# Grid attention with residual, then local 5x5 attention and output projection

A Trainium2 kernel in raw Bass, and a series of changes to it. Each change is traced through the code, then its result is given.

The kernel holds eight image pairs across 128 partitions and first runs batch-normalised grid attention over 64 units of eight 49-pixel grids each, with Pool adding the result back into `xs`. The sync queue stores the sum to DRAM, widens it with zero borders and reloads it as haloed strips into `xs_halves` and `xv`, which overlay the first phase's buffers in `arena`. For each of eight heads, DVE and Pool form score and value products in small rings, PE sums them into PSUM banks, and ACT scales pixels, copies scores, takes exponentials and evicts sums. DVE takes the maximum and the reciprocal of the softmax, and the halves go out to `attn_dram` before the final projection. In the local attention every compute engine works through a fixed order of steps, `VECTOR_ORDER`, `POOL_ORDER` or a list from `merge_orders`, and counted semaphores order the engines against each other.

## The inputs

The reference program's inputs, by name, type and shape:

~~~text
x: float32 [16, 64, 56, 56]
L0_conv_bn_gamma: float32 [64]
L0_conv_bn_beta: float32 [64]
L0_conv_bn_mean: float32 [64]
L0_conv_bn_var: float32 [64]
L0_conv_qk_w: float32 [128, 64]
L0_conv_v_w: float32 [64, 64]
L1_conv_w_out: float32 [64, 64]
L1_conv_b_out: float32 [64]
~~~

## The kernel

This version passes the check below. Parts that the changes do not touch are left out, as marked.

~~~python
from contextlib import ExitStack
import concourse.bass as bass
from concourse import mybir
F32 = mybir.dt.float32
ALU = mybir.AluOpType
ACT = mybir.ActivationFunctionType
AX_X = mybir.AxisListType.X
P = 128
B, C, H, W = 16, 64, 56, 56
HW = H * W
BP = B // 2
BANK = 512
WS = 7
NI = H // WS
S = WS * WS
SP = 64
ELT = 4 * S
UT = 2 * ELT
HEADS_R = 8
HEADS_T = HEADS_R // 2
UNITS = BP * NI
VW = 48
ATT_SCALE = 16 ** -0.5
BN_EPS = 1e-6
GN_EPS = 1e-5
CHUNKS = 7
STATS_UNIT = 6
STATS_OF = [range(CHUNKS + (BP - 1) * CHUNKS * q // (4 * STATS_UNIT), CHUNKS + (BP - 1) * CHUNKS * (q + 1) // (4 * STATS_UNIT))
            for q in range(4 * STATS_UNIT)]
PEEL = STATS_UNIT + 1
PAIRS_OF_TURN = [slice(0, 1), slice(1, BP), slice(0, BP)]
KS = 5
R = 2
RG = 8
GR = H // RG
HR = GR + 2 * R
WP = W + 2 * R
HALO = HR * WP
RAW = HR * W
PIX = GR * W
LH = 8
HD = C // LH
NK = KS * KS
CH = HD // 2
TILE = CH * (GR + R) * W
HALF_PLANE = [(dy, dx) for dy in (2, 1) for dx in range(-2, 3)] + [(0, 2), (0, 1), (0, 0)]
ALL_SHIFTS = [(dy, dx) for dy in range(-2, 3) for dx in range(-2, 3)]
def slot_of(dy, dx):
    return (dy + R) * KS + dx + R
def mirrored_columns(dx):
    return max(0, dx), max(0, -dx), W - abs(dx)
S_TILES = len(HALF_PLANE)
GROUPS = 4
GROUP = P // GROUPS
STORES = 16 * GROUPS
CONSTS, ROOM = 2300, 50904
ROW = W + 2 * R
LINE = R * ROW + BP * H * ROW
ZEROS = LINE // 12
STRIP = GR * ROW
SPREADS = 16 * GROUPS * GROUPS
MAX_PARTS, SUB_PARTS = 4, KS
S_RING, V_RING = 3, 3
W_BANKS = 2
RECIPROCAL_AT = 5
SCALE_AT = [1, 3]
SHARE_AT = 10
POOL_SHARE = [[(16, 17), (21, 22)]] * (LH - 1) + [[range(18, NK), range(15, NK)]]
LATE = (LH - 1, 1)
def shape_of(t):
    return GR + HALF_PLANE[t][0], W
def t_dy(t):
    return HALF_PLANE[t][0]
def vector_order():
    order = [("score", 0, t, a) for t in range(S_TILES) for a in range(2)]
    for j in range(LH):
        order += [("max", j, m) for m in range(MAX_PARTS)] + [("sub", j, m) for m in range(SUB_PARTS)]
        own = [("value", j, half, k) for half in range(2) for k in range(NK) if k not in POOL_SHARE[j][half]]
        at = len(own) - RECIPROCAL_AT
        order += own[:at] + [("reciprocal", j)] + own[at:]
    return order + [("norm",) + LATE]
def pool_order():
    order = []
    for j in range(1, LH + 1):
        own = [[("value", j - 1, half, k) for k in POOL_SHARE[j - 1][half]] for half in range(2)]
        if j == LH:
            order += [("scale", j - 2, 0), ("scale", j - 2, 1)] + own[0] + own[1] + [("scale", LH - 1, 0)]
            break
        for n, (t, a) in enumerate((t, a) for t in range(S_TILES) for a in range(2)):
            if j > 1 and n in SCALE_AT:
                order.append(("scale", j - 2, SCALE_AT.index(n)))
            order.append(("score", j, t, a))
            if n >= SHARE_AT and (n - SHARE_AT) % 2 == 0:
                order += own[0][:1]
                own[0] = own[0][1:]
        order += own[1]
        assert not own[0]
    return order
VECTOR_ORDER, POOL_ORDER = vector_order(), pool_order()
RING_ORDER = VECTOR_ORDER[:2 * S_TILES] + [step for step in POOL_ORDER if step[0] != "scale"]
V_ORDER = [step for step in VECTOR_ORDER if step[0] == "value"]
RING_AT = {step: n for n, step in enumerate(RING_ORDER)}
V_AT = {step: n for n, step in enumerate(V_ORDER)}
AT_FIRST = [("s", 0, 0), ("s", 0, 1), ("s", 1, 0), ("s", 1, 1), ("v", 0, 0), ("v", 0, 1)]
LATER = [("s", j, a) for j in range(2, LH) for a in range(2)] + [("v", j, a) for j in range(1, LH) for a in range(2)]
GROUP_ORDER = [0, 2, 1, 3]
EARLY = len(GROUP_ORDER) // 2
def s_buf(j, a):
    return 2 * (j % 2) + a
def merge_orders():
    LOADING, FIRST_LOADS = 15.0, {("s", 0): 4.0, ("s", 1): 12.0, ("v", 0): 20.0}
    TIMES = {"max": 4.6, "sub": 2.25, "reciprocal": 2.65}
    engine_of, time_of, needs, lag_of = {}, {}, {}, {}
    todo = {"dve": list(VECTOR_ORDER), "pool": list(POOL_ORDER), "pe": [], "act": []}
    def add(eng, step, time, after, lag=0.1):
        engine_of[step], time_of[step], needs[step], lag_of[step] = eng, time, [a for a in after if a], lag
        if eng in ("pe", "act"):
            todo[eng].append(step)
    def last_of(j, half):
        return [s for s in V_ORDER + RING_ORDER if s[:3] == ("value", j, half)]
    for n, step in enumerate(RING_ORDER):
        kind, j = step[:2]
        freed = ("sum", RING_ORDER[n - S_RING]) if n >= S_RING else None
# ... lines 124 to 137 left out
    for j in range(LH):
        for m in range(MAX_PARTS):
            add("dve", ("max", j, m), TIMES["max"], [("copy", j, S_TILES - 1)])
        for m in range(SUB_PARTS):
            add("dve", ("sub", j, m), TIMES["sub"], [("max", j, MAX_PARTS - 1)])
            add("act", ("exp", j, m), 1.85, [("sub", j, m)])
        add("dve", ("reciprocal", j), TIMES["reciprocal"], [("total", j, SUB_PARTS - 1)])
        for half in range(2):
            summed = [("sum", s) for s in last_of(j, half)]
            if (j, half) == LATE:
                add("dve", ("norm", j, half), 1.85, summed + [("reciprocal", j)], 3.0)
                continue
            add("act", ("evict", j, half), 1.6, summed + [("scale", j - 1, half) if j else None], 0.1)
            add("pool", ("scale", j, half), 3.0, [("evict", j, half), ("reciprocal", j)], 5.0)
        for m in range(SUB_PARTS):
            add("pe", ("total", j, m), 3.4, [("exp", j, m), ("sub", j, SUB_PARTS - 1), ("total", j, m - 1) if m else None])
        cleared = [("total", j - 2, SUB_PARTS - 1)] if j >= 2 else [("pixels", "v", 0, 1, CH + 1)]
        if j >= 2:
            cleared += [("weight", n) for n, v in enumerate(V_ORDER) if v[1] == j - 2][-1:]
            cleared += [s for s in RING_ORDER if s[:2] == ("value", j - 2)][-1:]
        add("act", ("borders", j), 1.0, cleared)
        for t in range(S_TILES):
            rows, cols = shape_of(t)
            before = ("copy", j, t - 1) if t else ("copy", j - 1, S_TILES - 1) if j else None
            for a in range(2):
                n = RING_AT[("score", j, t, a)]
                add("pe", ("sum", ("score", j, t, a)), 0.2 + 1.67e-3 * rows * cols,
                    [("score", j, t, a), before, ("sum", RING_ORDER[n - 1]) if n else None], 0.6 if j else 0.1)
            add("act", ("copy", j, t), (1 if HALF_PLANE[t] == (0, 0) else 2) * 0.5,
                [("sum", ("score", j, t, 1)), ("borders", j)], 0.4 if j else 0.1)
    for j in range(LH):
        for half in range(2):
            before = ("evict", j, 0) if half else ("evict", j - 1, 1) if j else None
            steps = last_of(j, half)
            for s in steps:
                earlier = None
                if s in RING_AT and RING_AT[s] > 0:
                    earlier = ("sum", RING_ORDER[RING_AT[s] - 1])
                elif s in V_AT and V_AT[s]:
                    earlier = ("sum", V_ORDER[V_AT[s] - 1])
# ... lines 178 to 216 left out
ORDERS = merge_orders()
def build(nc, x, bn_gamma, bn_beta, bn_mean, bn_var, qk_w, v_w, w_out, b_out, out):
    x1_dram = nc.dram_tensor("x1_dram", (2 * C, BP, HW), F32).ap()
    x1_flat = nc.dram_tensor("x1_wide_dram", (1, 2 * C * LINE + R * ROW), F32).ap()
    x1_lines = x1_flat[0:1, 0:2 * C * LINE].rearrange("o (p n) -> p (o n)", p=2 * C)
    x1_wide = x1_lines[:, R * ROW:].rearrange("p (bp h w) -> p bp h w", bp=BP, h=H)
    attn_dram = nc.dram_tensor("attn_dram", (2, C, BP, RG, PIX), F32).ap()
# ... lines 224 to 226 left out
    with ExitStack() as ctx:
        def sem(name):
            return ctx.enter_context(nc.semaphore(name))
        consts = ctx.enter_context(nc.sbuf_tensor("consts", [P, CONSTS], F32))
        arena = ctx.enter_context(nc.sbuf_tensor("arena", [P, ROOM], F32))
        PS = ctx.enter_context(nc.psum_tensor("PS", [P, 8, BANK], F32))
        used = [0, 0]
        def const(n):
            used[0] += n
            assert used[0] <= CONSTS
            return consts[:, used[0] - n:used[0]]
        def room(n):
            used[1] += n
            assert used[1] <= ROOM, used[1]
            return arena[:, used[1] - n:used[1]]
# ... lines 242 to 276 left out
        rden = [room(HEADS_R) for _ in range(2)]
        o_tok = [room(2 * 2 * 2 * C).rearrange("p (e u b c) -> p e u b c", b=2, e=2, u=2) for _ in range(2)]
        res = [room(UT) for _ in range(2)]
        zeros = room(ZEROS)
        used[1] = 0
        xs_halves = [room(GROUPS * HALO).rearrange("p (g h w) -> p g h w", g=GROUPS, h=HR) for _ in range(4)]
        sc = [room(NK * PIX).rearrange("p (k n) -> p k n", k=NK)]
        early_pairs = used[1] // HW
        ring = [room(TILE) for _ in range(S_RING)]
        xv = room(HD * HALO).rearrange("p (c h w) -> p c h w", c=HD, h=HR)
        sc.append(room(NK * PIX).rearrange("p (k n) -> p k n", k=NK))
        v_tiles = [room(CH * PIX) for _ in range(V_RING)]
        room(2)
        lden_of_rows = room(GROUPS * PIX).rearrange("p (i n) -> p i n", i=GROUPS)
        o_loc = [room(CH * PIX).rearrange("p (c n) -> p c n", c=CH) for _ in range(2)]
        smax, lsum = PS[:, 1, 0:PIX], PS[:, 1, 0:PIX]
        used[1] = 0
        x1_in = [room(HW) for _ in range(BP)]
        at_in = [room(HW) for _ in range(BP)]
        x_loaded = [sem(f"x_loaded{i}") for i in range(BP)]
        par_loaded = sem("par_loaded")
        w_zeroed = sem("w_zeroed")
        masks_ready = sem("masks_ready")
        bufs_zeroed = sem("bufs_zeroed")
        w_transposed = sem("w_transposed")
        wT_ready = sem("wT_ready")
# ... lines 303 to 331 left out
        edges_stored = sem("edges_stored")
        zeros_ready = sem("zeros_ready")
        x1_stored = [sem(f"x1_stored{late}") for late in range(2)]
        x1_widened = [sem(f"x1_widened{late}") for late in range(2)]
        xs_early = [sem(f"xs_early{n}") for n in range(4)]
        xs_loaded = [sem(f"xs_loaded{n}") for n in range(4)]
        xv_loaded = [sem(f"xv_loaded{a}") for a in range(2)]
        pixels_scaled = sem("pixels_scaled")
        xs_ready = [sem(f"xs_ready{n}") for n in range(4)]
        xv_ready = [sem(f"xv_ready{a}") for a in range(2)]
        dve_score = sem("dve_score")
        pool_tile = sem("pool_tile")
        ring_summed = sem("ring_summed")
        sc_copied = sem("sc_copied")
        lmax_done = sem("lmax_done")
        lsub_done = sem("lsub_done")
        lexp_done = sem("lexp_done")
        total_done = sem("total_done")
        lden_done = sem("lden_done")
        lden_spread = sem("lden_spread")
        weight_placed = sem("weight_placed")
        v_made = sem("v_made")
        v_summed = sem("v_summed")
        evicted = sem("evicted")
        out_scaled = sem("out_scaled")
        out_norm = sem("out_norm")
        o_stored = [sem(f"o_stored{half}") for half in range(2)]
        x1_reloaded = [sem(f"x1_reloaded{i}") for i in range(BP)]
        attn_loaded = [sem(f"attn_loaded{i}") for i in range(BP)]
        fproj = sem("fproj")
        fin_ready = sem("fin_ready")
        out_stored = sem("out_stored")
        block = ctx.enter_context(nc.Block())
        def unit_pixels(u):
            off = (u // NI) * HW + (u % NI) * W
            first = arena[:, off:off + 1] if isinstance(u, int) else arena[:, bass.ds(off, 1)]
            return bass.AP(first.tensor, first.offset, [list(first.ap[0]), [1, NI], [NI * W, WS], [NI, WS]])
        def of_pair(t, u):
            return t[:, u // NI:u // NI + 1] if isinstance(u, int) else t[:, bass.ds(u // NI, 1)]
        def residue(buf, e, r):
            return buf[:, e * ELT + r:e * ELT + r + 4 * (SP - 1) + 1:4]
        def score_banks(k):
            first = 2 + 2 * (k % 2)
            return first, first + 1
        def by_tile(t):
            return t.rearrange("p (j i) -> p i j", i=2)
        def units(eng, unit, peel=1):
            for u in range(peel):
                unit(u, u % 2, u == 0, False)
            with eng.Fori(0, (UNITS - 1 - peel) // 2) as i:
                unit(peel + 2 * i, peel % 2, False, False)
                unit(peel + 1 + 2 * i, 1 - peel % 2, False, False)
            for u in range(peel + (UNITS - 1 - peel) // 2 * 2, UNITS):
                unit(u, u % 2, False, u == UNITS - 1)
        def await_ring_tile(eng, step):
            n = RING_AT[step]
            if n < 2 * S_TILES:
                eng.wait_ge(dve_score, n + 1)
            else:
                eng.wait_ge(pool_tile, n + 1 - 2 * S_TILES)
        def await_scores_made(eng, j, a):
            await_ring_tile(eng, ("score", j, S_TILES - 1, a))
        def await_half_made(eng, j, half):
            eng.wait_ge(v_made, 1 + max(n for n, step in enumerate(V_ORDER) if step[:3] == ("value", j, half)))
            if POOL_SHARE[j][half]:
                await_ring_tile(eng, ("value", j, half, POOL_SHARE[j][half][-1]))
        def await_half_summed(eng, j, half):
            eng.wait_ge(v_summed, 1 + max(n for n, step in enumerate(V_ORDER) if step[:3] == ("value", j, half)))
            if POOL_SHARE[j][half]:
                eng.wait_ge(ring_summed, 1 + RING_AT[("value", j, half, POOL_SHARE[j][half][-1])])
        def await_room_for_half(eng, j, half):
            if j:
                eng.wait_ge(o_stored[half], STORES * j)
        def score_operands(step):
# ... lines 406 to 408 left out
            X = xs_halves[s_buf(j, a)]
# ... lines 410 to 414 left out
        def shifted_values(half, k):
            dy, dx = ALL_SHIFTS[k]
            return xv[:, half * CH:(half + 1) * CH, R + dy:R + dy + GR, R + dx:R + dx + W]
        def over_channels(weight):
            return weight.rearrange("p (h w) -> p h w", w=W).unsqueeze(1).to_broadcast([P, CH, GR, W])
        def by_channel(tile):
            return tile.rearrange("p (c h w) -> p c h w", c=CH, h=GR)
        @block.sync
        def _(sp):
            sp.dma_start(xs[:, 0, :], x_rows[:, 0, :]).then_inc(x_loaded[0], 16)
            sp.wait_ge(w_zeroed, 1)
            for b2 in range(2):
                rows = slice(b2 * C, (b2 + 1) * C)
                sp.dma_start(w_nat[b2][:, rows], qk_w).then_inc(par_loaded, 16)
                sp.dma_start(w_nat[2][rows, rows], v_w).then_inc(par_loaded, 16)
                sp.dma_start(w_nat[3][rows, rows], w_out).then_inc(par_loaded, 16)
                for n, v in enumerate((bn_gamma, bn_beta, bn_mean, bn_var, b_out)):
                    sp.dma_start(par[rows, n:n + 1], v.rearrange("(c o) -> c o", o=1)).then_inc(par_loaded, 16)
            for bp in range(1, BP):
                sp.dma_start(xs[:, bp, :], x_rows[:, bp, :]).then_inc(x_loaded[bp], 16)
            sp.wait_ge(zeros_ready, 1)
            for n in range(0, LINE, ZEROS):
                sp.dma_start(x1_lines[:, n:n + ZEROS], zeros).then_inc(edges_stored, 16)
            sp.dma_start(x1_flat[0:1, 2 * C * LINE:], zeros[0:1, 0:R * ROW]).then_inc(edges_stored, 16)
            def store_x1(bp):
                sp.dma_start(x1_dram[:, bp, :], xs[:, bp, :]).then_inc(x1_stored[bp > BP // 2], 16)
            def widen_x1(u):
                sp.wait_ge(added, u + 1)
                bp, row = u // NI, u % NI
                src = xs[:, bp, :].rearrange("p (a i w) -> p a i w", i=NI, w=W)[:, :, row]
                dst = x1_wide[:, bp].rearrange("p (a i) w -> p a i w", i=NI)[:, :, row, R:R + W]
                sp.dma_start(dst, src).then_inc(x1_widened[bp > BP // 2], 16)
            def load_for_scores(j, a, g, loaded):
                off = (g // 2 * C + j * HD + a * CH) * LINE + BP // 2 * (g % 2) * H * ROW
                at = x1_flat[0:1, off:off + 1]
                src = bass.AP(at.tensor, at.offset, [[LINE, CH], [STRIP, GROUP], [1, HALO]])
                n = s_buf(j, a)
                sp.dma_start(xs_halves[n][:, g].rearrange("p h w -> p (h w)"), src).then_inc(loaded[n], 16)
            def load_for_values(j, a):
                for b2 in range(2):
                    off = (b2 * C + j * HD + a * CH) * LINE
                    at = x1_flat[0:1, off:off + 1]
                    src = bass.AP(at.tensor, at.offset, [[STRIP, C], [LINE, CH], [1, HALO]])
                    dst = xv[b2 * C:(b2 + 1) * C, a * CH:(a + 1) * CH].rearrange("p c h w -> p c (h w)")
                    sp.dma_start(dst, src).then_inc(xv_loaded[a], 16)
            def load(kind, j, a):
                if kind == "s":
                    await_scores_made(sp, j - 2, a)
                    for g in GROUP_ORDER:
                        load_for_scores(j, a, g, xs_loaded)
                else:
                    await_half_made(sp, j - 1, a)
                    load_for_values(j, a)
            def spread(j):
                sp.wait_ge(lden_done, j + 1)
                if j:
                    sp.wait_ge(out_scaled, 2 * j)
                for i in range(GROUPS):
                    for c in range(CH):
                        sp.dma_start(lden_of_rows[c * GROUP:(c + 1) * GROUP, i],
                                     lden[i * GROUP:(i + 1) * GROUP]).then_inc(lden_spread, 16)
            def store_half(j, half):
                if (j, half) == LATE:
                    sp.wait_ge(out_norm, 1)
                else:
                    sp.wait_ge(out_scaled, 2 * j + half + 1)
                for i in range(GROUPS):
                    b2, first = i * GROUP // C, i * GROUP % C
                    dst = attn_dram[b2, j * HD + half * CH:j * HD + half * CH + CH].rearrange("c bp rg n -> c (bp rg) n")
                    sp.dma_start(dst[:, first:first + GROUP], o_loc[half][:, i]).then_inc(o_stored[half], 16)
            sp.wait_ge(edges_stored, 16 * (LINE // ZEROS + 1))
            for bp in range(BP // 2 + 1):
# ... lines 487 to 497 left out
                for u in range(bp * NI, (bp + 1) * NI):
                    widen_x1(u)
                if bp < BP - 1:
                    store_x1(bp)
            sp.wait_ge(x1_widened[1], 16 * NI * (BP // 2 - 1))
            for j in range(2):
                for a in range(2):
                    for g in GROUP_ORDER[EARLY:]:
                        load_for_scores(j, a, g, xs_loaded)
                if j == 0:
                    store_x1(BP - 1)
                    for a in range(2):
                        sp.wait_ge(xs_loaded[s_buf(0, a)], 16 * EARLY)
            sp.wait_ge(x1_stats, UNITS)
            for a in range(2):
                load_for_values(0, a)
            sp.wait_ge(x1_stored[1], 16 * (BP // 2 - 1))
            def reload_x1(bp):
                sp.dma_start(x1_in[bp], x1_dram[:, bp, :]).then_inc(x1_reloaded[bp], 16)
            def reload_early():
                for a in range(2):
                    await_scores_made(sp, LH - 1, a)
                sp.wait_ge(total_done, LH - 1)
                sp.wait_ge(weight_placed, V_AT[V_ORDER[-1]] + 1 - sum(step[1] == LH - 1 for step in V_ORDER))
                for half in range(2):
                    await_half_made(sp, LH - 2, half)
                for bp in range(early_pairs):
                    reload_x1(bp)
# ... lines 526 to 534 left out
            for half in range(2):
                sp.wait_ge(o_stored[half], STORES * LH)
            for bp in range(BP):
                if bp >= early_pairs:
# ... lines 539 to 545 left out
        def _(pool):
# ... lines 547 to 552 left out
            nc.gpsimd.memset(edge_ones, 1.0)
            nc.gpsimd.memset(no_rows, 0.0).then_inc(no_rows_ready, 1)
            nc.gpsimd.memset(slot_mask, 1.0).then_inc(masks_ready, 1)
            pool.wait_ge(masks_ready, 1)
            nc.gpsimd.affine_select(out=ident, in_=ident, compare_op=ALU.not_equal, fill=1.0, base=0,
# ... lines 558 to 575 left out
                                        channel_multiplier=RG)
            nc.gpsimd.affine_select(out=groups, in_=groups, compare_op=ALU.is_ge, fill=0.0, base=1,
                                    pattern=[[2, C], [0, 2]], channel_multiplier=-1)
            nc.gpsimd.affine_select(out=slots, in_=slots, compare_op=ALU.is_ge, fill=0.0, base=15,
                                    pattern=[[16, 4], [64, 2]], channel_multiplier=-1).then_inc(masks_ready, 1)
            pool.wait_ge(masks_ready, 3)
            nc.gpsimd.tensor_tensor(head_mask, slots[:, :, 0], slots[:, :, 1], ALU.add)
            for u in range(2):
                for b2 in range(2):
                    nc.gpsimd.memset(qk_sb[u][b2][:, UT:UT + SP], 0.0)
                    nc.gpsimd.memset(v_bd[u][b2], 0.0)
                nc.gpsimd.memset(v_ch[u], 0.0)
            nc.gpsimd.memset(zeros, 0.0).then_inc(zeros_ready, 1)
            for q in probs:
                i = nc.gpsimd.memset(q, 0.0)
            i.then_inc(bufs_zeroed, 1)
            pool.wait_ge(bufs_zeroed, 1)
            for u in range(2):
                for e in range(2):
                    nc.gpsimd.memset(v_bd[u][e][0:SP, :, 32:33], 1.0)
                    i = nc.gpsimd.memset(v_bd[u][e][SP:P, :, 33:34], 1.0)
            i.then_inc(bufs_zeroed, 1)
            def expand_keys(k, up):
                b2, e = k // 2, k % 2
                for r in range(2):
                    keys = residue(qk_sb[up][b2], e, 2 + r)[:, 0:S]
                    i = nc.gpsimd.tensor_tensor(k_bd[k][:, r], keys.unsqueeze(1).to_broadcast([P, HEADS_T, S]),
                                                head_mask.unsqueeze(2).to_broadcast([P, HEADS_T, S]), ALU.mult)
                i.then_inc(kbd_ready, 1)
            def add_residual(u, up):
                pool.wait_ge(res_ready, 2 * u + 2)
                v = unit_pixels(u)
                nc.gpsimd.tensor_tensor(v, v, res[up].rearrange("p (i a c) -> p i a c", i=NI, a=WS),
                                        ALU.add).then_inc(added, 1)
            def unit(u, up, first, last):
                for k in range(4):
# ... lines 612 to 621 left out
            def room_in_ring(step):
                if RING_AT[step] >= S_RING:
                    pool.wait_ge(ring_summed, RING_AT[step] + 1 - S_RING)
            def score_product(step):
                _, j, t, a = step
                if t == 0:
                    pool.wait_ge(xs_ready[s_buf(j, a)], j // 2 + 1)
                room_in_ring(step)
                tile, x_part, by = score_operands(step)
                nc.gpsimd.tensor_tensor(tile, x_part, by, ALU.mult).then_inc(pool_tile, 1)
            def value_product(step):
                _, j, half, k = step
                pool.wait_ge(xv_ready[half], j + 1)
                pool.wait_ge(lexp_done, SUB_PARTS * j + k // KS + 1)
                room_in_ring(step)
                tile = by_channel(ring[RING_AT[step] % S_RING][:, 0:CH * PIX])
                by = shifted_values(half, k), over_channels(sc[j % 2][:, k, :])
                if ALL_SHIFTS[k][1] == -1:
                    by = by[::-1]
                nc.gpsimd.tensor_tensor(tile, *by, ALU.mult).then_inc(pool_tile, 1)
            def scale_half(j, half):
                pool.wait_ge(evicted, 2 * j + half + 1)
                pool.wait_ge(lden_spread, SPREADS * (j + 1))
                nc.gpsimd.tensor_tensor(o_loc[half], o_loc[half], lden_of_rows, ALU.mult).then_inc(out_scaled, 1)
            for step in POOL_ORDER:
                if step[0] == "score":
# ... lines 648 to 653 left out
        def _(act):
            act.wait_ge(wT_ready, 1)
            nc.scalar.activation(bn_inv, bn_off, ACT.Sqrt).then_inc(sq_out, 1)
            def group_roots(turn):
                pairs = PAIRS_OF_TURN[turn]
                act.wait_ge(sq_in, turn + 1)
                nc.scalar.activation(g_dev[:, pairs], g_std[:, pairs], ACT.Sqrt).then_inc(sq_out, 1)
# ... lines 661 to 664 left out
            def gather(u, up):
                nc.scalar.activation(tok[up].rearrange("p (i a c) -> p i a c", i=NI, a=WS), unit_pixels(u),
                                     ACT.Identity, bias=of_pair(t_bias, u), scale=of_pair(t_scale, u)
                                     ).then_inc(tok_ready, 1)
            def copy_qk(u, up, b2):
                act.wait_ge(proj_done, 3 * u + b2 + 1)
                nc.scalar.activation(qk_sb[up][b2][:, 0:UT], PS[:, 0, 0:UT], ACT.Copy).then_inc(proj_copied, 1)
            def copy_v(u, up):
                act.wait_ge(proj_done, 3 * u + 3)
                nc.scalar.activation(v_ch[up][:, :, :, 0:S], PS[:, 0, 0:UT].rearrange("p (e s r) -> p e r s", e=2, r=4),
                                     ACT.Relu).then_inc(proj_copied, 1)
            def place_values(u, up, e):
                act.wait_ge(vtr_done, u + 1)
                groups = PS[:, 1, e * 2 * P:(e + 1) * 2 * P].rearrange("p (g n) -> p g n", n=16)
                for h in range(2):
                    rows = slice(h * SP, h * SP + S)
                    i = nc.scalar.activation(v_bd[up][e][rows, :, h * 16:h * 16 + 16], groups[rows], ACT.Copy)
                i.then_inc(vbd_ready, 1)
            def exponentials(n, k):
                act.wait_ge(sub_done, n + 1)
                nc.scalar.activation(probs[k][:, :, 0:S], probs[k][:, :, 0:S], ACT.Exp,
                                     scale=ATT_SCALE).then_inc(exp_done, 1)
            def copy_transposed(n, k, ready=True):
                act.wait_ge(pt_done, n + 1)
                if not (isinstance(n, int) and n < 2):
                    act.wait_ge(pv_done, n - 1)
                nc.scalar.activation(probs_T[k % 2].rearrange("p j n -> p (j n)"), PS[:, 7, :],
                                     ACT.Copy).then_inc(pt_copied, 1)
# ... lines 693 to 713 left out
                    nc.scalar.preload_act_table(ACT.Exp)
                    act.wait_ge(affine_ready, 2)
            units(act, unit, peel=PEEL)
            copy_transposed(4 * UNITS - 1, 3)
            group_roots(2)
            nc.scalar.preload_act_table(ACT.Exp)
            act.wait_ge(row_par_ready, 1)
            def normalise_pixels(kind, j, a, piece):
                X = xs_halves[s_buf(j, a)] if kind == "s" else xv[:, a * CH:(a + 1) * CH]
                if piece < GROUPS:
                    if kind == "s":
                        n = GROUP_ORDER[piece]
                        if piece == 0 and j < 2:
                            act.wait_ge(xs_early[s_buf(j, a)], 16 * EARLY)
                        elif piece == (EARLY if j < 2 else 0):
                            act.wait_ge(xs_loaded[s_buf(j, a)], 16 * (EARLY + GROUPS * (j // 2)))
                        scale, bias = (par_s[:, m, 2 * j + a, n:n + 1] for m in range(2))
                    else:
                        n = piece
                        if n == 0:
                            act.wait_ge(xv_loaded[a], 32 * (j + 1))
                        chan = j * HD + a * CH + n
                        scale, bias = (row_par[:, m * C + chan:m * C + chan + 1] for m in range(2))
                    pixels = X[:, n, :, R:R + W]
                    i = nc.scalar.activation(pixels, pixels, ACT.Identity, bias=bias, scale=scale)
                    if piece == GROUPS - 1:
                        i.then_inc(pixels_scaled, 1)
                    return
                end = piece - GROUPS
                if end == 0:
                    act.wait_ge(pixels_scaled, PIXEL_ORDER.index((kind, j, a)) + 1)
                h = (0, R + GR)[end]
                rows = X[:, :, h:h + R, R:R + W]
                i = nc.scalar.activation(rows, rows, ACT.Copy, scale=edge[:, end:end + 1])
                if end == 1:
                    i.then_inc(xs_ready[s_buf(j, a)] if kind == "s" else xv_ready[a], 1)
            PIXEL_ORDER = [step[1:4] for step in ORDERS["act"] if step[0] == "pixels" and step[4] == GROUPS - 1]
            def clear_borders(j):
                if j >= 2:
                    act.wait_ge(total_done, j - 1)
                    for half in range(2):
                        if POOL_SHARE[j - 2][half]:
                            await_ring_tile(act, ("value", j - 2, half, POOL_SHARE[j - 2][half][-1]))
                for dx in (-2, -1, 1, 2):
                    slots = sorted(slot_of(-dy, -dx) for dy, x in HALF_PLANE if x == dx)
# ... lines 759 to 763 left out
            def copy_scores(j, t):
                dy, dx = HALF_PLANE[t]
                act.wait_ge(ring_summed, RING_AT[("score", j, t, 1)] + 1)
                src = PS[:, 0, 0:(GR + dy) * W].rearrange("p (h w) -> p h w", w=W)
                dst = sc[j % 2][:, slot_of(dy, dx), :].rearrange("p (h w) -> p h w", w=W)
# ... lines 769 to 774 left out
            def exponentials_of_part(j, m):
                act.wait_ge(lsub_done, SUB_PARTS * j + m + 1)
                v = sc[j % 2][:, m * KS:(m + 1) * KS, :].rearrange("p k n -> p (k n)")
                nc.scalar.activation(v, v, ACT.Exp).then_inc(lexp_done, 1)
            def place_weight(n):
                _, j, _, k = V_ORDER[n]
                if k % KS == 0 or n == 0 or V_ORDER[n - 1][2] != V_ORDER[n][2]:
                    act.wait_ge(lexp_done, SUB_PARTS * j + k // KS + 1)
                if n >= W_BANKS:
                    act.wait_ge(v_made, n + 1 - W_BANKS)
                nc.scalar.activation(PS[:, 2 + n % W_BANKS, 0:PIX], sc[j % 2][:, k, :], ACT.Copy).then_inc(weight_placed, 1)
            def evict_half(j, half):
                await_half_summed(act, j, half)
                await_room_for_half(act, j, half)
                nc.scalar.activation(o_loc[half], PS[:, 4:8, 0:PIX], ACT.Copy).then_inc(evicted, 1)
            for step in ORDERS["act"]:
                if step[0] == "pixels":
# ... lines 792 to 803 left out
        def _(dve):
            steps = [0]
            def step(i):
                steps[0] += 1
                i.then_inc(st, 1)
                dve.wait_ge(st, steps[0])
            def group_stats(stage, turn, chunks):
# ... lines 811 to 819 left out
                elif stage == 1:
# ... lines 821 to 823 left out
                    step(nc.vector.tensor_tensor(g_s, g_d, g_d, ALU.mult))
                    nc.vector.tensor_tensor(tmp, g_s, var, ALU.add).then_inc(gn_in, 1)
                elif stage == 2:
                    dve.wait_ge(gn_out, 2 * turn + 2)
                    nc.vector.tensor_scalar(g_s, paired, GN_EPS, None, ALU.add).then_inc(sq_in, 1)
                else:
                    dve.wait_ge(sq_out, turn + 2)
# ... lines 831 to 833 left out
            def stats(chunks):
                for n in chunks:
                    if n % CHUNKS == 0:
                        dve.wait_ge(x_loaded[n // CHUNKS], 16)
                    w = HW // CHUNKS
                    i = nc.vector.bn_stats(chunk_stats[:, 6 * n:6 * n + 6],
                                           xs[:, n // CHUNKS, n % CHUNKS * w:(n % CHUNKS + 1) * w])
                return i
            def affine(i, pairs):
                step(i)
                nc.vector.tensor_scalar(t_scale[:, pairs], g_rstd[:, pairs], bn_inv, None, ALU.mult)
                nc.vector.tensor_scalar(t_bias[:, pairs], g_bias[:, pairs], bn_inv, bn_off, ALU.mult,
                                        ALU.add).then_inc(affine_ready, 1)
            step(stats(range(CHUNKS)))
            dve.wait_ge(par_loaded, 16 * 16)
# ... lines 849 to 888 left out
            def order_tokens(u, up):
                dve.wait_ge(ot_done, u + 1)
                if not (isinstance(u, int) and u < 2):
                    dve.wait_ge(added, u - 1)
                for e in range(2):
                    src = PS[:, 1, e * 2 * P:(e + 1) * 2 * P].rearrange("p (h r s) -> p h r s", h=2, r=2)[:, :, :, 0:S]
                    dst = res[up][:, e * ELT:(e + 1) * ELT].rearrange("p (s r h) -> p h r s", r=2, h=2)
                    nc.vector.tensor_copy(dst, src).then_inc(res_ready, 1)
# ... lines 897 to 912 left out
            def unit_stats(u):
                s = chunk_stats[:, 6 * u:6 * u + 6] if isinstance(u, int) else chunk_stats[:, bass.ds(6 * u, 6)]
                nc.vector.bn_stats(s, unit_pixels(u)).then_inc(x1_stats, 1)
# ... lines 916 to 937 left out
            def score_product(task):
                _, j, t, a = task
                if t == 0:
                    dve.wait_ge(xs_ready[s_buf(0, a)], 1)
                if RING_AT[task] >= S_RING:
                    dve.wait_ge(ring_summed, RING_AT[task] + 1 - S_RING)
                tile, x_part, by = score_operands(task)
                nc.vector.tensor_tensor(tile, x_part, by, ALU.mult).then_inc(dve_score, 1)
            def max_part(j, m):
                if m == 0:
                    dve.wait_ge(sc_copied, S_TILES * (j + 1))
                w = PIX // MAX_PARTS
                nc.vector.tensor_reduce(smax[:, m * w:(m + 1) * w],
                                        sc[j % 2][:, :, m * w:(m + 1) * w].rearrange("p k n -> p n k"),
                                        AX_X, ALU.max).then_inc(lmax_done, 1)
            def subtract_part(j, m):
                if m == 0:
                    dve.wait_ge(lmax_done, MAX_PARTS * (j + 1))
                v = sc[j % 2][:, m * KS:(m + 1) * KS, :]
                nc.vector.tensor_tensor(v, v, smax.unsqueeze(1).to_broadcast([P, KS, PIX]),
                                        ALU.subtract).then_inc(lsub_done, 1)
# ... lines 959 to 968 left out
            def reciprocal_of_total(j):
                dve.wait_ge(total_done, j + 1)
                if j:
                    dve.wait_ge(lden_spread, SPREADS * j)
                nc.vector.reciprocal(lden, lsum).then_inc(lden_done, 1)
            def norm_half(j, half):
                await_half_summed(dve, j, half)
                await_room_for_half(dve, j, half)
                dve.wait_ge(lden_spread, SPREADS * (j + 1))
                nc.vector.tensor_tensor(o_loc[half], PS[:, 4:8, 0:PIX], lden_of_rows, ALU.mult).then_inc(out_norm, 1)
# ... lines 979 to 1000 left out
        def _(pe):
# ... lines 1002 to 1006 left out
            def pair_means(turn, k):
                pe.wait_ge(gn_in, 2 * turn + k + 1)
                nc.tensor.matmul(PS[:, 1, 0:BP], pair_mean, t_tmp, start=True, stop=True).then_inc(gn_out, 1)
# ... lines 1010 to 1012 left out
            def project_qk(u, up, b2):
                if b2 == 0:
                    pe.wait_ge(tok_ready, u + 1)
                if not (isinstance(u, int) and u == 0 and b2 == 0):
                    pe.wait_ge(proj_copied, 3 * u + b2)
                nc.tensor.matmul(PS[:, 0, 0:UT], wqk_T[b2], tok[up], start=True, stop=True).then_inc(proj_done, 1)
            def project_v(u, up):
                pe.wait_ge(proj_copied, 3 * u + 2)
                nc.tensor.matmul(PS[:, 0, 0:UT], wv_T, tok[up], start=True, stop=True).then_inc(proj_done, 1)
            def transpose_v(u, up):
                pe.wait_ge(proj_copied, 3 * u + 3)
# ... lines 1024 to 1030 left out
            def scores(n, k, up):
# ... lines 1032 to 1034 left out
                for r in range(2):
                    for i, bank in enumerate(score_banks(k)):
                        rows = slice(i * SP, (i + 1) * SP)
                        dst = PS[r * SP:(r + 1) * SP, bank, 0:HEADS_T * SP].rearrange("p (h s) -> p h s", s=SP)[:, :, 0:S]
                        mm = nc.tensor.matmul(dst, residue(qk_sb[up][b2], e, r)[rows], k_bd[k][rows, r],
                                              start=True, stop=True)
                mm.then_inc(s_done, 1)
            def transpose_probs(n, k):
                pe.wait_ge(exp_done, n + 1)
                if not (isinstance(n, int) and n < 1):
                    pe.wait_ge(pt_copied, n)
                for j in range(4):
                    i = nc.tensor.transpose(PS[:, 7, j * P:(j + 1) * P],
                                            probs[k][:, 2 * j:2 * j + 2, :].rearrange("p h s -> p (h s)"), ident)
                i.then_inc(pt_done, 1)
# ... lines 1050 to 1106 left out
            pe.wait_ge(pair_ready, 1)
            nc.tensor.transpose(PS[0:2 * BP, 1, 0:P], g_pair, ident).then_inc(sel_done, 1)
            pe.wait_ge(pair_ready, 2)
            for n in range(2):
# ... lines 1111 to 1114 left out
            def sum_scores(task):
# ... lines 1116 to 1118 left out
                await_ring_tile(pe, task)
                rows, cols = shape_of(t)
                tile = ring[RING_AT[task] % S_RING]
                for g in range(GROUPS):
                    mm = nc.tensor.matmul(PS[g * GROUP:(g + 1) * GROUP, 0, 0:rows * cols], fold,
                                          tile[:, g * rows * cols:(g + 1) * rows * cols], start=a == 0, stop=a == 1)
                mm.then_inc(ring_summed, 1)
            def total(j, m):
                if m == 0:
                    pe.wait_ge(lsub_done, SUB_PARTS * (j + 1))
                pe.wait_ge(lexp_done, SUB_PARTS * j + m + 1)
                for k in range(m * KS, (m + 1) * KS):
                    mm = nc.tensor.matmul(lsum, ident, sc[j % 2][:, k, :], start=k == 0, stop=k == NK - 1)
                if m == SUB_PARTS - 1:
                    mm.then_inc(total_done, 1)
            summed = {}
            def sum_values(task):
                _, j, half, k = task
                if task in V_AT:
                    n = V_AT[task]
                    pe.wait_ge(v_made, n + 1)
                    tile = v_tiles[n % V_RING]
                else:
                    await_ring_tile(pe, task)
                    tile = ring[RING_AT[task] % S_RING]
# ... lines 1144 to 1147 left out
                for i in range(GROUPS):
                    for c in range(CH):
                        src, dst = slice(i * GROUP, (i + 1) * GROUP), slice(c * GROUP, (c + 1) * GROUP)
                        mm = nc.tensor.matmul(PS[dst, 4 + i, 0:PIX], ident[src, src], tile[src, c * PIX:(c + 1) * PIX],
                                              start=done == 0, stop=done == NK - 1)
                mm.then_inc(v_summed if task in V_AT else ring_summed, 1)
            for step in ORDERS["pe"]:
                if step[0] == "total":
# ... lines 1156 to 1169 left out
_INS = ["x", "L0_conv_bn_gamma", "L0_conv_bn_beta", "L0_conv_bn_mean", "L0_conv_bn_var", "L0_conv_qk_w",
        "L0_conv_v_w", "L1_conv_w_out", "L1_conv_b_out"]
def kernel(**inputs):
# ... lines 1173 to 1178 left out
    for name in _INS:
        a = _np.ascontiguousarray(inputs[name])
        arrays[f"in_{name}_dram"] = a
        args.append(nc.dram_tensor(f"in_{name}_dram", a.shape, _mybir.dt.from_np(a.dtype), kind="ExternalInput").ap())
    args.append(nc.dram_tensor("out_dram", (B, C, H, W), _mybir.dt.float32, kind="ExternalOutput").ap())
# ... lines 1184 to 1187 left out
~~~

## The check

Each version is built for the chip and then run in the instruction-level simulator with its race detector on. The run must end, and the outputs must be finite and agree with the reference within bounds. A version can fail by a data race (a PSUM bank conflict among them), a semaphore race, a deadlock, NaN or inf, wrong values, a read of memory that it has not written, or a refusal by the build. The simulator fills memory that was never written with NaN and refuses most reads of bytes that still belong to an earlier tile.

## Change 1, to the kernel above

This one passes the check and is taken as given; a later change starts from it.

~~~diff
--- before.py
+++ after.py
@@ -62,10 +62,10 @@
 MAX_PARTS, SUB_PARTS = 4, KS
 S_RING, V_RING = 3, 3
 W_BANKS = 2
-RECIPROCAL_AT = 5
+RECIPROCAL_AT = 9
 SCALE_AT = [1, 3]
-SHARE_AT = 10
-POOL_SHARE = [[(16, 17), (21, 22)]] * (LH - 1) + [[range(18, NK), range(15, NK)]]
+SHARE_AT = [[9, 13], [18, 21, 24]]
+POOL_SHARE = [[(16, 18), (17, 21, 22)]] * (LH - 1) + [[range(18, NK), range(15, NK)]]
 LATE = (LH - 1, 1)
 def shape_of(t):
     return GR + HALF_PLANE[t][0], W
@@ -90,11 +90,9 @@
             if j > 1 and n in SCALE_AT:
                 order.append(("scale", j - 2, SCALE_AT.index(n)))
             order.append(("score", j, t, a))
-            if n >= SHARE_AT and (n - SHARE_AT) % 2 == 0:
-                order += own[0][:1]
-                own[0] = own[0][1:]
-        order += own[1]
-        assert not own[0]
+            for half in range(2):
+                if n in SHARE_AT[half]:
+                    order.append(own[half][SHARE_AT[half].index(n)])
     return order
 VECTOR_ORDER, POOL_ORDER = vector_order(), pool_order()
 RING_ORDER = VECTOR_ORDER[:2 * S_TILES] + [step for step in POOL_ORDER if step[0] != "scale"]
@@ -108,6 +106,7 @@
 def s_buf(j, a):
     return 2 * (j % 2) + a
 def merge_orders():
+    SUM_LAG = 1.5
     LOADING, FIRST_LOADS = 15.0, {("s", 0): 4.0, ("s", 1): 12.0, ("v", 0): 20.0}
     TIMES = {"max": 4.6, "sub": 2.25, "reciprocal": 2.65}
     engine_of, time_of, needs, lag_of = {}, {}, {}, {}
@@ -150,7 +149,7 @@
             add("act", ("evict", j, half), 1.6, summed + [("scale", j - 1, half) if j else None], 0.1)
             add("pool", ("scale", j, half), 3.0, [("evict", j, half), ("reciprocal", j)], 5.0)
         for m in range(SUB_PARTS):
-            add("pe", ("total", j, m), 3.4, [("exp", j, m), ("sub", j, SUB_PARTS - 1), ("total", j, m - 1) if m else None])
+            add("pe", ("total", j, m), 1.6, [("exp", j, m), ("sub", j, SUB_PARTS - 1), ("total", j, m - 1) if m else None])
         cleared = [("total", j - 2, SUB_PARTS - 1)] if j >= 2 else [("pixels", "v", 0, 1, CH + 1)]
         if j >= 2:
             cleared += [("weight", n) for n, v in enumerate(V_ORDER) if v[1] == j - 2][-1:]
@@ -162,7 +161,7 @@
             for a in range(2):
                 n = RING_AT[("score", j, t, a)]
                 add("pe", ("sum", ("score", j, t, a)), 0.2 + 1.67e-3 * rows * cols,
-                    [("score", j, t, a), before, ("sum", RING_ORDER[n - 1]) if n else None], 0.6 if j else 0.1)
+                    [("score", j, t, a), before, ("sum", RING_ORDER[n - 1]) if n else None], SUM_LAG if j else 0.1)
             add("act", ("copy", j, t), (1 if HALF_PLANE[t] == (0, 0) else 2) * 0.5,
                 [("sum", ("score", j, t, 1)), ("borders", j)], 0.4 if j else 0.1)
     for j in range(LH):
@@ -1128,7 +1127,10 @@
                     pe.wait_ge(lsub_done, SUB_PARTS * (j + 1))
                 pe.wait_ge(lexp_done, SUB_PARTS * j + m + 1)
                 for k in range(m * KS, (m + 1) * KS):
-                    mm = nc.tensor.matmul(lsum, ident, sc[j % 2][:, k, :], start=k == 0, stop=k == NK - 1)
+                    for i in range(GROUPS):
+                        rows = slice(i * GROUP, (i + 1) * GROUP)
+                        mm = nc.tensor.matmul(lsum[rows], ident[rows, rows], sc[j % 2][rows, k, :],
+                                              start=k == 0, stop=k == NK - 1)
                 if m == SUB_PARTS - 1:
                     mm.then_inc(total_done, 1)
             summed = {}
~~~

## Change 2, to the kernel above

~~~diff
--- before.py
+++ after.py
@@ -449,7 +449,7 @@
                 at = x1_flat[0:1, off:off + 1]
                 src = bass.AP(at.tensor, at.offset, [[LINE, CH], [STRIP, GROUP], [1, HALO]])
                 n = s_buf(j, a)
-                sp.dma_start(xs_halves[n][:, g].rearrange("p h w -> p (h w)"), src).then_inc(loaded[n], 16)
+                sp.dma_start(xs_halves[n][:, g].rearrange("p h w -> p (h w)"), src).then_inc(xs_loaded[n], 16)
             def load_for_values(j, a):
                 for b2 in range(2):
                     off = (b2 * C + j * HD + a * CH) * LINE
~~~

The change makes `load_for_scores` increment `xs_loaded[n]` on every call, whichever semaphore list the caller passes as `loaded`. Two things are to be checked: whether every wait on `xs_early` in `normalise_pixels` still has increments that satisfy it, and whether each count awaited on `xs_loaded`, in the sync queue and in `normalise_pixels`, still stands for the loads whose bytes are then used.

At piece 0 of heads 0 and 1, `normalise_pixels` awaits `xs_early[s_buf(j, a)]` at `16 * EARLY` = 32 before it scales groups 0 and 2. Those groups are loaded through `load_for_scores`, whose increment now goes to `xs_loaded[n]`. `xs_early` stays at 0 and ACT would stand there for good, which is one fault.

Buffer 0 has four loads for head 0, of 16 each: groups 0 and 2, then groups 1 and 3 from `GROUP_ORDER[EARLY:]`. All four now count on `xs_loaded[0]`. The sync queue awaits `xs_loaded[s_buf(0, a)]` at 32, meant for groups 1 and 3, but groups 0 and 2 make 32 as well. The Trainium skill's page "DMA: Bandwidth & Descriptors" states that DMAs sharing a semaphore can fill each other's counts, so 32 does not say which pair has landed.

The sync queue reaches this wait without any of ACT's pixel work. ACT's stall becomes a deadlock only once every queue has stopped, so the ambiguous semaphore wait is met first.

Verdict: it fails with a semaphore race.

Result: the version failed with a semaphore race.

~~~text
SemaphoreRace: SP (I-245) waits for semaphore $153 xs_loaded0 >= 32, which can be met by SP (I-180) (incremented it to 16), SP (I-181) (incremented it to 32) and also by SP (I-239) (incremented it to 48), SP (I-240) (incremented it to 64): on hardware the wait may pass after either.
~~~

## Change 3, to the kernel above

~~~diff
--- before.py
+++ after.py
@@ -507,7 +507,7 @@
                 if j == 0:
                     store_x1(BP - 1)
                     for a in range(2):
-                        sp.wait_ge(xs_loaded[s_buf(0, a)], 16 * EARLY)
+                        sp.wait_ge(xs_loaded[s_buf(0, a)], 16 * GROUPS)
             sp.wait_ge(x1_stats, UNITS)
             for a in range(2):
                 load_for_values(0, a)
~~~

The change raises the count that the sync queue awaits on `xs_loaded[s_buf(0, a)]`, after the first head's later loads, from `16 * EARLY` to `16 * GROUPS`. Two things are to be checked: whether the loads issued before that wait bring `xs_loaded` to the new count, and whether nothing the wait depends on is queued behind it, such as the second head's loads or `load_for_values`.

Ahead of the wait, the pass for `j == 0` calls `load_for_scores` for `GROUP_ORDER[EARLY:]`, groups 1 and 3, for each `a`. Each call adds 16, so `xs_loaded[0]` and `xs_loaded[1]` come to 32. Groups 0 and 2 count elsewhere: ACT awaits them on `xs_early`, and ACT's count for head 2, `16 * (EARLY + GROUPS * (j // 2))` = 96, is made of two loads of head 0 and four of head 2. The new count `16 * GROUPS` is 64, so 32 are missing.

The next increments of `xs_loaded[0]` come from `load("s", 2, 0)` on the same queue. It begins with `await_scores_made(sp, 0, 0)`, and those products need groups 1 and 3 of head 0, whose loads stand just ahead of the wait, so it lies behind the wait.

Head 1's loads of groups 1 and 3 and `load_for_values(0, a)` are queued behind it too. ACT awaits `xs_loaded[2]` at 32 for head 1, finds 0 and stops, and its later steps stop with it. The sync queue waits on increments that only its own later DMAs make.

Verdict: it deadlocks.

Result: the version deadlocked.

~~~text
DeadlockException: Deadlock detected!
simulate(): machine quiescent with 29 timeline(s) still parked — deadlock:
  core 0 I-1946: parked on SemWait { wait: SyncWait { sync_type: semaphore, id: 155, ant_name: Some("xs_loaded2"), wait_mode: sem_ge_imm, wait_value: Some(32), wait_reg: None }, receive_overhead_ns: 8 }
  core 0 I-1948: parked on DeviceAcquire { device: Engine { engine: Activation, component: WAIT_STAGE }, role: OTHER, parts: DeviceParts { mask: 65535, mode: 0 } }
  core 0 I-1949: parked on DeviceAcquire { device: Engine { engine: Activation, component: WAIT_STAGE }, role: OTHER, parts: DeviceParts { mask: 65535, mode: 0 } }
  core 0 I-1950: parked on DeviceAcquire { device: Engine { engine: Activation, component: WAIT_STAGE }, role: OTHER, parts: DeviceParts { mask: 65535, mode: 0 } }
[cut]
~~~

## Change 4, on top of change 1

~~~diff
--- before.py
+++ after.py
@@ -1127,10 +1127,7 @@
                     pe.wait_ge(lsub_done, SUB_PARTS * (j + 1))
                 pe.wait_ge(lexp_done, SUB_PARTS * j + m + 1)
                 for k in range(m * KS, (m + 1) * KS):
-                    for i in range(GROUPS):
-                        rows = slice(i * GROUP, (i + 1) * GROUP)
-                        mm = nc.tensor.matmul(lsum[rows], ident[rows, rows], sc[j % 2][rows, k, :],
-                                              start=k == 0, stop=k == NK - 1)
+                    mm = nc.tensor.matmul(lsum, ident, sc[j % 2][:, k, :], start=k == 0, stop=k == NK - 1)
                 if m == SUB_PARTS - 1:
                     mm.then_inc(total_done, 1)
             summed = {}
~~~

The change turns the four 32-partition matmuls per weight in `total` back into one matmul over all 128 partitions, leaving the retimed schedule as it is. Two things are to be checked: whether the single accumulation group in `lsum` holds every partition's full sum when `total_done` rises, and whether the `ORDERS` computed with a time of 1.6 for `total` remain free of a circular wait.

`lsum` is `PS[:, 1, 0:PIX]`, 392 fp32 in bank 1. Per head, `total` issues 25 matmuls of `ident` with `sc[j % 2][:, k, :]`, each covering all 128 partitions. Only `k == 0` has `start`; by the Trainium skill's PSUM page it clears the bank's bits on the quadrants written, here all four, and the other 24 add. PE's sums between the parts write bank 0 and banks 4 to 7. `smax` shares these bytes, but part 0 waits for `lsub_done` at `SUB_PARTS * (j + 1)`, when all five subtractions have read it. Matmuls complete in program order, so `total_done` on the last one stands for all 25.

The figure 1.6 is an argument of `add`, and the diff does not touch `merge_orders`, so `ORDERS` holds the same lists as in the version it starts from, which passes. `total` keeps both waits, their counts and its one increment per head. A circular wait is made of orders and counts, not of durations, and these are unchanged.

Verdict: it passes the check.

Result: the version passed the check.

## Change 5, to the kernel above

~~~diff
--- before.py
+++ after.py
@@ -723,10 +723,8 @@
                 if piece < GROUPS:
                     if kind == "s":
                         n = GROUP_ORDER[piece]
-                        if piece == 0 and j < 2:
-                            act.wait_ge(xs_early[s_buf(j, a)], 16 * EARLY)
-                        elif piece == (EARLY if j < 2 else 0):
-                            act.wait_ge(xs_loaded[s_buf(j, a)], 16 * (EARLY + GROUPS * (j // 2)))
+                        if piece in (0, EARLY):
+                            act.wait_ge(xs_loaded[s_buf(j, a)], 16 * (GROUPS * (j // 2) + (GROUPS if j > 1 or piece else EARLY)))
                         scale, bias = (par_s[:, m, 2 * j + a, n:n + 1] for m in range(2))
                     else:
                         n = piece
~~~

The change makes `normalise_pixels` await only `xs_loaded` for the score pixels, with new counts at pieces 0 and `EARLY`, where it awaited `xs_early` before the early pieces of the first two heads. Two things are to be checked: whether the increments of `xs_loaded` reach each new count without depending on ACT's later work, and whether each awaited count covers the loads of the groups scaled after it.

For head 0, `xs_loaded[0]` receives 16 each from groups 1 and 3, the `GROUP_ORDER[EARLY:]` loads, which makes 32. Groups 0 and 2 count on `xs_early`, which the diff leaves to the loads. The new counts are `16 * EARLY` = 32 at piece 0 and `16 * GROUPS` = 64 at piece `EARLY`, so the second is 32 short.

The next increments of `xs_loaded[0]` come from `load("s", 2, 0)`, since `s_buf(2, 0)` is 0. It first calls `await_scores_made(sp, 0, 0)`, which is `dve_score` at 25. DVE's first score product awaits `xs_ready[0]` at 1. That increment is made by ACT's own piece 5 of this buffer, behind the wait for 64. ACT, DVE and the sync queue wait in a ring.

As to coverage, the 32 at piece 0 counts groups 1 and 3, while pieces 0 and 1 scale groups 0 and 2, so that wait no longer names the bytes it guards. The four loads share one shape and one queue, hence the same SDMA engines, and an increment lands only after an engine's earlier writes, so the earlier loads of groups 0 and 2 have landed as well. The wait is met and holds nothing up; the unreachable 64 stops the kernel.

Verdict: it deadlocks.

Result: the version deadlocked.

~~~text
DeadlockException: Deadlock detected!
simulate(): machine quiescent with 61 timeline(s) still parked — deadlock:
  core 0 I-1928: parked on SemWait { wait: SyncWait { sync_type: semaphore, id: 153, ant_name: Some("xs_loaded0"), wait_mode: sem_ge_imm, wait_value: Some(64), wait_reg: None }, receive_overhead_ns: 8 }
  core 0 I-1930: parked on DeviceAcquire { device: Engine { engine: Activation, component: WAIT_STAGE }, role: OTHER, parts: DeviceParts { mask: 65535, mode: 0 } }
  core 0 I-1931: parked on DeviceAcquire { device: Engine { engine: Activation, component: WAIT_STAGE }, role: OTHER, parts: DeviceParts { mask: 65535, mode: 0 } }
  core 0 I-1932: parked on DeviceAcquire { device: Engine { engine: Activation, component: WAIT_STAGE }, role: OTHER, parts: DeviceParts { mask: 65535, mode: 0 } }
[cut]
~~~
